# A change to a kernel

A Trainium2 kernel in Tile for eight cores. Each change is traced through the code before it is run; then its result is given, and at the end why.

## The inputs

From the reference program:

~~~python
kernel_name = 'mk_adaln_d1_jaxref_r4_f0587b'
~~~

The reference program's inputs, by name, type and shape, before any split over the cores:

~~~text
L0_attn_x: bfloat16 [4, 2048, 256]
L0_attn_Wq: bfloat16 [256, 256]
L0_attn_bq: bfloat16 [256]
L0_attn_Wk: bfloat16 [256, 256]
L0_attn_bk: bfloat16 [256]
L0_attn_Wv: bfloat16 [256, 256]
L0_attn_bv: bfloat16 [256]
L0_attn_Wo: bfloat16 [256, 256]
L0_attn_bo: bfloat16 [256]
L0_attn_rel_key: bfloat16 [512, 16]
L0_ffn_gate_w: bfloat16 [8, 256]
L0_ffn_gate_b: bfloat16 [8]
L0_ffn_w1: bfloat16 [8, 256, 256]
L0_ffn_b1: bfloat16 [8, 256]
L0_ffn_w2: bfloat16 [8, 256, 256]
L0_ffn_b2: bfloat16 [8, 256]
L0_ffn_w3: bfloat16 [8, 256, 256]
L0_ffn_b3: bfloat16 [8, 256]
L0_c: bfloat16 [4, 256]
L0_wmod: bfloat16 [256, 1536]
~~~

## The kernel

This version passes the check below. Lines that stand in the diff are not repeated here, as marked.

~~~python
from collections import deque
import concourse.bass as bass
import concourse.tile as tile
from concourse import mybir
AF = mybir.ActivationFunctionType
ALU = mybir.AluOpType
BF = mybir.dt.bfloat16
F32 = mybir.dt.float32
U32 = mybir.dt.uint32
I32 = mybir.dt.int32
PSUM = bass.MemoryType.PSUM
NT = 8
EPS = 1e-5
BIG = 3.0e38
def input_shard_spec():
    b = ("core_a", "core_b")
    return {"L0_attn_x": (b, None, None), "L0_c": (b, None)}
def bc(ap, axis, n):
    a = ap.unsqueeze(axis)
    shape = list(a.shape)
    shape[axis] = n
    return a.to_broadcast(shape)
def kernel(tc, ins, outs):
    nc = tc.nc
    V, S, G, PE = nc.vector, nc.scalar, nc.gpsimd, nc.tensor
    x = ins["L0_attn_x"]
    out = outs[0]
    rho_sp = nc.sync.partition_id() % 2
    rho_pool = nc.gpsimd.partition_id() % 2
    rho_dve = nc.vector.partition_id() % 2
    from contextlib import ExitStack
    with ExitStack() as es:
# ... lines 33 to 39 stand in the diff
            return psM.tile(shape, dt, name=name, tag="m")
        ev = [nc.dram_tensor(f"ev{t}", [128, 8, 256], BF) for t in range(NT)]
        cwd = [nc.dram_tensor(f"cwd{t}", [8, 128], BF) for t in range(NT)]
        es.enter_context(tc.manual_schedule(engines={PE.engine, S.engine, V.engine, G.engine}))
        xn = {}
        def load_x(t):
            a = wk.tile([128, 2, 256], BF, name="xn", tag="xn", bufs=3)
            nc.sync.dma_start(out=a[:], in_=x[0, 256 * t:256 * t + 256, :].rearrange("(b p) f -> p b f", p=128))
            xn[t] = a
        def load(nm, shape, src, pl=cst, eng=nc.sync, **kw):
            a = pl.tile(shape, BF, name=nm, **kw)
            eng.dma_start(out=a[:], in_=src)
            return a
# ... lines 53 to 66 stand in the diff
        stk = cst.tile([NB, 128], BF, name="stk")
        nc.sync.dma_start(out=stk[0:16, :], in_=ins["L0_ffn_b1"][:, :].rearrange("e (k p) -> (e k) p", p=128))
# ... lines 69 to 75 stand in the diff
        nc.sync.dma_start(
            out=xo[:].unsqueeze(2),
            in_=x[0].rearrange("(t n two) f -> n t two f", two=2, t=NT)[:, :, bass.ds(rho_sp, 1), :])
        load_x(2)
        gw = load("gw", [8, 256], ins["L0_ffn_gate_w"][:, :])
        gb8 = load("gb8", [128, 8], ins["L0_ffn_gate_b"][None, :].to_broadcast([128, 8]))
        W = {}
        for i in (1, 2, 3):
            W[i] = cst.tile([128, 8, 2, 256], BF, name=f"w{i}")
            for e in range(0, 8, 2):
                nc.sync.dma_start(out=W[i][:, e:e + 2],
                                  in_=ins[f"L0_ffn_w{i}"][e:e + 2].rearrange("e (k p) o -> p e k o", p=128))
        b3 = load("b3", [8, 256], ins["L0_ffn_b3"][:, :])
        def wmod(k, lo, n):
            assert lo % 512 + n <= 512
            return wmc[lo // 512][:, k, lo % 512:lo % 512 + n]
        idf = cst.tile([128, 128], F32, name="idf")
        V.memset(idf[:], 1.0)
        G.affine_select(out=idf[:], in_=idf[:], pattern=[[-1, 128]], compare_op=ALU.is_equal, fill=0.0,
                        base=0, channel_multiplier=1)
        idb = cst.tile([128, 128], BF, name="idb")
# ... lines 97 to 104 stand in the diff
        V.tensor_scalar(i2[:], ii[:], 4, 1, ALU.logical_shift_right, ALU.bitwise_and)
        par = cst.tile([128, 2], F32, name="par")
        for c in range(2):
            V.tensor_scalar(par[:, c:c + 1], i2[:], c, None, ALU.is_equal)
# ... lines 109 to 118 stand in the diff
            G.affine_select(out=W0[:], in_=W0[:], pattern=[[1, 130]], compare_op=ALU.is_ge, fill=0.0,
                            base=0, channel_multiplier=-1)
            G.tensor_copy(msk[:], W0[:, bass.ds(rho_pool, 64, 2)])
            for b0, b1 in ((0, 2), (2, 16)):
                G.memset(Vh[:, b0:b1, :, 16:17], 1.0)
                G.memset(Vh[:, b0:b1, 16, 0:16], 0.0)
            G.iota(iota8[:], pattern=[[1, 8]], base=0, channel_multiplier=0, allow_small_or_imprecise_dtypes=True)
        msk = cst.tile([128, 64], BF, name="msk")
        Kt = cst.tile([128, 2, 2048], BF, name="Kt")
        Vt = cst.tile([128, 16, 17 * 17], BF, name="Vt")
        Vh = Vt[:].rearrange("p b (h d) -> p b h d", d=17)
# ... lines 130 to 138 stand in the diff
                    PE.matmul(p[:, m:m + 1], wmod(k, lo + 128 * m, 128), silb[:, k:k + 1],
                              start=(k == 0), stop=(k == 1))
        def ln(srcs, dst, t0=False):
            nb = len(srcs)
            mv = wk.tile([128, nb, 2], F32, name="mv", tag="mv", bufs=3)
            for b in range(nb):
                st = wk.tile([128, 6], F32, name="st", tag="st", bufs=4)
                V.bn_stats(st[:], srcs[b])
                V.bn_aggr(mv[:, b, :], st[:])
            ve = wk.tile([128, nb], F32, name="ve", tag="ve", bufs=3)
            rs = wk.tile([128, nb], F32, name="rs", tag="rs", bufs=3)
            G.tensor_scalar(ve[:], mv[:, :, 1], EPS, None, ALU.add)
            G.tensor_tensor(rs[:], ve[:], mhalf[:, 0:nb], ALU.pow)
            def fin():
# ... lines 153 to 164 stand in the diff
            def a():
                if t + 2 < NT and t > 0:
                    load_x(t + 2)
                xh = wk.tile([128, 2, 256], BF, name="xh", tag="xh")
                st["fin"] = ln([xn[t][:, b, :] for b in range(2)], [xh[:, b, :] for b in range(2)])
                st["xh"] = xh
            def a2():
                st["fin"]()
            def b():
                xh = st["xh"]
                p = ps([128, 2, 2, 128], BF, name="pxT")
                for k in range(2):
                    for b in range(2):
                        PE.transpose(p[:, k, b, :], xh[:, b, 128 * k:128 * k + 128], idb[:])
                hT = wk.tile([128, 2, 256], BF, name="hT", tag="hT")
                for k in range(2):
                    src = p[:, k].rearrange("p b n -> p (b n)")
                    if first and k == 1:
                        S.activation(hT[:, k, :], src, AF.Identity, bias=mA[:, k:k + 1], scale=mA[:, 2 + k:3 + k])
                    else:
                        V.tensor_scalar(hT[:, k, :], src, mA[:, 2 + k:3 + k], mA[:, k:k + 1], ALU.mult, ALU.add)
                hq = wk.tile([128, 2, 128], BF, name="hq", tag="hq")
                V.tensor_copy(hq[:], hT[:, :, bass.ds(rho_dve, 128, 2)])
                st["hT"], st["hq"] = hT, hq
            def kk():
                hT = st["hT"]
                p = ps([128, 2, 256], name="pK")
                for j in range(2):
                    for k in range(2):
                        PE.matmul(p[:, j, :], Wk[:, k, 128 * j:128 * j + 128], hT[:, k, :],
                                  start=(k == 0), stop=(k == 1))
                if first:
                    S.copy(Kt[:, :, 256 * t:256 * t + 256], p[:])
                else:
# ... lines 199 to 218 stand in the diff
                for b in range(2):
                    for k in range(2):
# ... lines 221 to 262 stand in the diff
                def g():
# ... lines 264 to 282 stand in the diff
                p = ps([128, NB], BF, name="pst")
                PE.transpose(p[:], stk[:], idb[0:NB, 0:NB])
                bT = cst.tile([128, NB], BF, name="bT")
                V.tensor_copy(bT[:], p[:])
                D["bT"] = bT
                p = ps([128, 4], name="pmB")
                modmm(p, 768, 4)
                mB = cst.tile([128, 4], F32, name="mB")
                V.tensor_copy(mB[:, 0:2], p[:, 0:2])
                V.tensor_scalar(mB[:, 2:4], p[:, 2:4], 1.0, None, ALU.add)
                D["mB"] = mB
            def gate(nm, lo):
                def f():
                    p = ps([128, 256], name="pg")
                    for k in range(2):
                        PE.matmul(p[:], silb[:, k:k + 1].to_broadcast([128, 128]), wmod(k, lo, 256),
                                  start=(k == 0), stop=(k == 1))
                    s = wk.tile([128, 256], F32, name="gs", tag="gs", bufs=1)
                    V.tensor_scalar(s[:], p[:], 0.0, None, ALU.is_ge)
                    g = cst.tile([128, 256], F32, name=nm)
                    V.scalar_tensor_tensor(g[:], p[:], 0.25, s[:], ALU.max, ALU.mult)
                    V.tensor_scalar(s[:], p[:], 0.0, None, ALU.is_lt)
                    a = wk.tile([128, 256], F32, name="gabs", tag="gabs", bufs=1)
                    V.scalar_tensor_tensor(a[:], p[:], -0.25, s[:], ALU.min, ALU.mult)
                    G.tensor_tensor(g[:], g[:], a[:], ALU.add)
                    D[nm] = g
                return f
            def b():
                bT = D["bT"]
                p = ps([128, 256], name="pbo")
                for k in range(2):
                    PE.matmul(p[:], bT[:, 32 + k:33 + k].to_broadcast([128, 128]), Wo[:, k, :],
                              start=(k == 0), stop=(k == 1))
                s = wk.tile([128, 256], F32, name="bos", tag="gs", bufs=1)
                V.tensor_tensor(s[:], p[:], bo[:], ALU.add)
                D["gbo"] = cst.tile([128, 256], F32, name="gbo")
                V.tensor_tensor(D["gbo"][:], s[:], D["ga"][:], ALU.mult)
                p = ps([128, 2, 8], BF, name="pgw")
                for k in range(2):
                    PE.transpose(p[:, k, :], gw[:, 128 * k:128 * k + 128], idb[0:8, 0:8])
                D["gwT"] = cst.tile([128, 2, 8], F32, name="gwT")
                V.tensor_copy(D["gwT"][:], p[:])
            return [(a, .6), (gate("ga", 512), .3), (b, .4), (gate("gb", 1280), .3)]
        def late_moe():
            def a():
                bT = D["bT"]
                nb1 = cst.tile([128, 8, 2], BF, name="nb1")
                V.tensor_scalar(nb1[:].rearrange("p e k -> p (e k)"), bT[:, 0:16], -1.0, None, ALU.mult)
                D["nb1"] = nb1
                p = ps([128, 8, 2], name="pb2")
                for e in range(8):
                    for m in range(2):
                        for k in range(2):
                            PE.matmul(p[:, e, m:m + 1], W[2][:, e, k, 128 * m:128 * m + 128],
                                      bT[:, 2 * e + k:2 * e + k + 1], start=(k == 0), stop=(k == 1))
                b2p = cst.tile([128, 8, 2], F32, name="b2p")
                V.tensor_tensor(b2p[:].rearrange("p e m -> p (e m)"), p[:].rearrange("p e m -> p (e m)"),
                                bT[:, 16:32], ALU.add)
                nb2 = cst.tile([128, 8, 2], F32, name="nb2")
                V.tensor_scalar(nb2[:], b2p[:], -1.0, None, ALU.mult)
                D["nb2"] = nb2
                ZB = cst.tile([128, 8, 2, 8], BF, name="ZB")
                G.memset(ZB[:], 0.0)
                for e in range(8):
                    G.tensor_copy(ZB[:, e, :, e], b2p[:, e, :])
                D["ZB"] = ZB
            def b():
                p = ps([8, 256], name="pb3")
                for e in range(8):
                    for k in range(2):
                        PE.matmul(p[:], D["ZB"][:, e, k, :], W[3][:, e, k, :],
                                  start=(e == 0 and k == 0), stop=(e == 7 and k == 1))
                b3p = cst.tile([8, 256], BF, name="b3p")
                V.tensor_tensor(b3p[:], p[:], b3[:], ALU.add)
                D["b3p"] = b3p
            return [(a, 1.8), (b, 1.7)]
        X2, H2, CWB, CWT = {}, {}, {}, {}
        def post_tasks(t):
            st = {}
            def a():
                p = ps([128, 2, 2, 4, 32], BF, name="pOt")
                for m in range(4):
                    PE.transpose(p[:, m // 2, m % 2].rearrange("p r c -> p (r c)"), OT[t][:, m, :], idb[:])
                rl = wk.tile([128, 2, 2, 4], F32, name="rl", tag="rl")
                V.reciprocal(rl[:].rearrange("p c j r -> p (c j) r"), p[:, :, :, :, 16].rearrange("p c j r -> p (c j) r"))
                at = wk.tile([128, 2, 4, 2, 16], BF, name="at", tag="at")
                for j in range(2):
                    V.tensor_tensor(at[:, j].rearrange("p r c d -> p c r d"), p[:, :, j, :, 0:16],
                                    bc(rl[:, :, j], 3, 16), ALU.mult)
                st["at"] = at
                xb = wk.tile([128, 256], F32, name="xb", tag="xb")
                G.tensor_tensor(xb[:], xo[:, t, :], D["gbo"][:], ALU.add)
                st["xb"] = xb
            def b():
                af = st["at"][:].rearrange("p j r c d -> p (j r c d)")
                p = ps([128, 2, 128], BF, name="paT")
                for k in range(2):
                    PE.transpose(p[:, k, :], af[:, 128 * k:128 * k + 128], idb[:])
                aT = wk.tile([128, 2, 128], BF, name="aT", tag="aT")
                V.tensor_copy(aT[:], p[:])
                st["aT"] = aT
            def c():
                p = ps([128, 256], name="pWo")
                for k in range(2):
# ... lines 387 to 393 stand in the diff
                st["xh"] = xh
            def c2():
                st["fin"]()
            def d():
                p = ps([128, 2, 128], name="ph2")
                for k in range(2):
                    PE.transpose(p[:, k, :], st["xh"][:, 128 * k:128 * k + 128], idf[:])
                h32 = wk.tile([128, 2, 128], F32, name="h32", tag="h32")
# ... lines 402 to 409 stand in the diff
                for k in range(2):
                    PE.matmul(p[:], st["h32"][:, k, :], D["gwT"][:, k, :], start=(k == 0), stop=(k == 1))
                lg = wk.tile([128, 8], F32, name="lg", tag="lg")
                V.tensor_tensor(lg[:], p[:], gb8[:], ALU.add)
                mx = wk.tile([128, 8], F32, name="mx", tag="mx")
                V.max(mx[:], lg[:])
                nm = wk.tile([128, 1], F32, name="nm", tag="nm")
                V.tensor_scalar(nm[:], mx[:, 0:1], -1.0, None, ALU.mult)
                ix = wk.tile([128, 8], U32, name="ix", tag="ix")
                V.max_index(ix[:], mx[:], lg[:])
                ixf = wk.tile([128, 2], F32, name="ixf", tag="ixf")
                V.tensor_copy(ixf[:], ix[:, 0:2])
                ex = wk.tile([128, 8], F32, name="ex", tag="ex")
                sm = wk.tile([128, 1], F32, name="sm", tag="sm")
                S.activation(ex[:], lg[:], AF.Exp, bias=nm[:], accum_out=sm[:])
                st.update(ex=ex, sm=sm, ixf=ixf)
            def e2():
                ex, sm, ixf = st["ex"], st["sm"], st["ixf"]
                rc = wk.tile([128, 1], F32, name="rc", tag="rc")
                V.reciprocal(rc[:], sm[:])
                pr = wk.tile([128, 2], F32, name="pr", tag="pr")
                V.tensor_scalar(pr[:], ex[:, 0:2], rc[:], None, ALU.mult)
                c1 = wk.tile([128, 8], F32, name="c1", tag="c1")
                V.tensor_scalar(c1[:], iota8[:], ixf[:, 0:1], pr[:, 0:1], ALU.is_equal, ALU.mult)
                c2 = wk.tile([128, 8], F32, name="c2", tag="c2")
                V.tensor_scalar(c2[:], iota8[:], ixf[:, 1:2], pr[:, 1:2], ALU.is_equal, ALU.mult)
                cw = wk.tile([128, 8], BF, name="cw", tag="cw")
                V.tensor_tensor(cw[:], c1[:], c2[:], ALU.add)
                st["cw"] = cw
# ... lines 439 to 510 stand in the diff
        pr0[1][0]()
        p = ps([128, 4], name="pmA")
# ... lines 513 to 589 stand in the diff
            pv.popleft()[0]()
        while post or moe:
            if post:
                post.popleft()[0]()
            for _ in range(2):
                if moe:
                    moe.popleft()[0]()
        for f, _ in moe_tasks(NT - 1):
            f()
~~~

## The check

Each version is built for the chip and then run in the instruction-level simulator with its race detector on. The run must end, and the outputs must be finite and agree with the reference within bounds. A version can fail by a data race, a semaphore race, a deadlock, NaN or inf, wrong values, a read of memory that it has not written, or a refusal by the build. The simulator fills memory that was never written with NaN and refuses most reads of bytes that still belong to an earlier tile. Tile gives a tile its slot at its first write; tiles of one tag take their slots in the order in which the code first writes them, while other ready work may be reordered; a deadlock over slots is found when the kernel is built.

## Change 1, to the kernel above

~~~diff
--- before.py
+++ after.py
@@ -33,7 +33,8 @@
         pool = lambda name, bufs, **k: es.enter_context(tc.tile_pool(name=name, bufs=bufs, **k))
         cst = pool("cst", 1)
         wk = pool("wk", 2)
-        pp = pool("pp", 38)
+        pn = pool("pn", 2)
+        pf = pool("pf", 24)
         psS = pool("psS", 3, space=PSUM)
         psM = pool("psM", 2, space=PSUM)
         def ps(shape, dt=F32, name="m"):
@@ -53,14 +54,14 @@
         load_x(0)
         cT = load("cT", [128, 2], ins["L0_c"][0, :].rearrange("(k p) -> p k", p=128), eng=nc.scalar)
         wm_src = ins["L0_wmod"][:, :].rearrange("(k p) o -> p k o", p=128)
-        wmc = [load("wmod0", [128, 2, 512], wm_src[:, :, 0:512], pp, nc.scalar, tag="P")]
+        wmc = [load("wmod0", [128, 2, 512], wm_src[:, :, 0:512], pf, nc.scalar, tag="F")]
         rk = ins["L0_attn_rel_key"]
         rkt = load("rkt", [128, 4, 16], rk[:, :].rearrange("(b p) d -> p b d", p=128))
         R0 = load("R0", [128, 16], rk[0:1, :].to_broadcast([128, 16]))
         wsrc = lambda nm: ins["L0_attn_" + nm][:, :].rearrange("(k p) o -> p k o", p=128)
         Wk = load("Wk", [128, 2, 256], wsrc("Wk"))
         Wq = load("Wq", [128, 2, 256], wsrc("Wq"), eng=nc.scalar)
-        bqr = load("bqr", [1, 256], ins["L0_attn_bq"][None, :], eng=nc.scalar)
+        bqT = load("bqT", [128, 2], ins["L0_attn_bq"][:].rearrange("(j p) -> p j", p=128), eng=nc.scalar)
         Wv = load("Wv", [128, 2, 256], wsrc("Wv"))
         load_x(1)
         NB = 34
@@ -69,7 +70,7 @@
         nc.sync.dma_start(out=stk[16:32, :], in_=ins["L0_ffn_b2"][:, :].rearrange("e (k p) -> (e k) p", p=128))
         nc.sync.dma_start(out=stk[32:34, :], in_=ins["L0_attn_bv"][:].rearrange("(k p) -> k p", p=128))
         for i in (1, 2):
-            wmc.append(load(f"wmod{i}", [128, 2, 512], wm_src[:, :, 512 * i:512 * i + 512], pp, tag="P"))
+            wmc.append(load(f"wmod{i}", [128, 2, 512], wm_src[:, :, 512 * i:512 * i + 512], pf, tag="F"))
         Wo = load("Wo", [128, 2, 256], wsrc("Wo"))
         bo = load("bo", [128, 256], ins["L0_attn_bo"][None, :].to_broadcast([128, 256]))
         xo = cst.tile([128, NT, 256], BF, name="xo")
@@ -97,8 +98,6 @@
         G.tensor_copy(idb[:], idf[:])
         mhalf = cst.tile([128, 2], F32, name="mhalf")
         V.memset(mhalf[:], -0.5)
-        one1 = cst.tile([1, 1], BF, name="one1")
-        V.memset(one1[:], 1.0)
         ii = cst.tile([128, 1], I32, name="ii")
         G.iota(ii[:], pattern=[[0, 1]], base=0, channel_multiplier=1)
         i2 = cst.tile([128, 1], I32, name="i2")
@@ -109,10 +108,14 @@
         RTp = cst.tile([128, 832], BF, name="RTp")
         V.memset(RTp[:, 0:160], 0.0)
         V.memset(RTp[:, 672:832], 0.0)
-        psel = cst.tile([128, 2, 256], BF, name="psel")
-        nsel = cst.tile([128, 64, 2], BF, name="nsel")
-        V.tensor_copy(psel[:], bc(par[:], 2, 256))
-        V.tensor_copy(nsel[:], bc(par[:], 1, 64))
+        sel8 = cst.tile([128, 8, 8, 16], BF, name="sel8")
+        G.tensor_copy(sel8[:], bc(idb[:].rearrange("p (i d) -> p i d", d=16), 2, 8))
+        i3 = cst.tile([128, 1], I32, name="i3")
+        V.tensor_scalar(i3[:], ii[:], 4, None, ALU.logical_shift_right)
+        i4 = cst.tile([128, 16, 8], I32, name="i4")
+        G.iota(i4[:], pattern=[[0, 16], [1, 8]], base=0, channel_multiplier=0)
+        mask8 = cst.tile([128, 128], BF, name="mask8")
+        V.tensor_tensor(mask8[:], i3[:].to_broadcast([128, 128]), i4[:].rearrange("p a b -> p (a b)"), ALU.is_equal)
         def late_early():
             W0 = cst.tile([128, 130], F32, name="W0")
             G.memset(W0[:], 1.0)
@@ -130,9 +133,8 @@
         iota8 = cst.tile([128, 8], F32, name="iota8")
         silb = cst.tile([128, 2], BF, name="silb")
         mA = cst.tile([128, 4], F32, name="mA")
-        bqT = cst.tile([128, 4], F32, name="bqT")
         T = cst.tile([128, 768], BF, name="T")
-        QZ, B2 = {}, {}
+        QZ, B8 = {}, {}
         def modmm(p, lo, n):
             for m in range(n):
                 for k in range(2):
@@ -153,12 +155,6 @@
                 for b in range(nb):
                     V.tensor_scalar(dst[b], srcs[b], mv[:, b, 0:1], rs[:, b:b + 1], ALU.subtract, ALU.mult)
             return fin
-        Wqd = cst.tile([128, 2, 2, 8, 2, 16], BF, name="Wqd")
-        wqd = lambda k, m: Wqd[:, k].rearrange("p c a w d -> p (c a w d)")[:, 128 * m:128 * m + 128]
-        bqd = cst.tile([1, 2, 8, 2, 16], BF, name="bqd")
-        def dup(dst, src, eng):
-            for w in range(2):
-                eng(dst[:, :, :, w, :], src.rearrange("p (a c d) -> p c a d", c=2, d=16))
         def proj_tasks(t):
             st = {}
             first = t == 0
@@ -199,20 +195,27 @@
                     V.tensor_copy(Kt[:, :, 256 * t:256 * t + 256], p[:])
             def q():
                 hq = st["hq"]
-                p = ps([128, 2, 2, 128], name="pQ")
-                for m in range(4):
+                p = ps([128, 2, 128], name="pQ")
+                for j in range(2):
                     for k in range(2):
-                        PE.matmul(p[:, m // 2, m % 2, :], wqd(k, m), hq[:, k, :], start=(k == 0), stop=(k == 1))
-                Q = wk.tile([128, 2, 2, 128], BF, name="Q", tag="Q", bufs=1)
-                V.tensor_tensor(Q[:].rearrange("p c j n -> p (c j) n"), p[:].rearrange("p c j n -> p (c j) n"),
-                                bc(bqT[:], 2, 128), ALU.add)
+                        PE.matmul(p[:, j, :], Wq[:, k, 128 * j:128 * j + 128], hq[:, k, :], start=(k == 0), stop=(k == 1))
+                Q = wk.tile([128, 2, 128], BF, name="Q", tag="Q")
+                V.tensor_tensor(Q[:], p[:], bc(bqT[:], 2, 128), ALU.add)
+                st["Q"] = Q
                 QZ[t] = wk.tile([128, 2, 2, 128], BF, name="QZ", tag="QZ")
-                B2[t] = wk.tile([128, 2, 2, 128], BF, name="B2", tag="B2")
-                E = V
-                E.tensor_tensor(QZ[t][:].rearrange("p c j n -> p c (j n)"), Q[:].rearrange("p c j n -> p c (j n)"),
-                                psel[:], ALU.mult)
-                E.tensor_tensor(B2[t][:].rearrange("p c j n -> p (c j) n"), Q[:].rearrange("p c j n -> p (c j) n"),
-                                bc(nsel[:].rearrange("p a b -> p (a b)"), 1, 4), ALU.mult)
+                for c in range(2):
+                    V.tensor_scalar(QZ[t][:, c], Q[:], par[:, c:c + 1], None, ALU.mult)
+            def s8(r):
+                def f():
+                    if r == 0:
+                        B8[t] = wk.tile([128, 4, 2, 2, 128], BF, name="B8", tag="B8")
+                    p = ps([128, 2, 256], name="pS8")
+                    for c in range(2):
+                        PE.matmul(p[:, c, :], sel8[:, 2 * r + c].rearrange("p a d -> p (a d)"),
+                                  st["Q"][:].rearrange("p j n -> p (j n)"), start=True, stop=True)
+                    V.tensor_tensor(B8[t][:, r].rearrange("p c j n -> p (c j) n"),
+                                    p[:].rearrange("p c (j n) -> p (c j) n", j=2), bc(mask8[:], 1, 4), ALU.mult)
+                return f
             def v():
                 hT = st["hT"]
                 p = ps([128, 2, 256], name="pV")
@@ -221,42 +224,60 @@
                         PE.matmul(p[:, b, :], hT[:, k, 128 * b:128 * b + 128], Wv[:, k, :],
                                   start=(k == 0), stop=(k == 1))
                 V.tensor_copy(Vh[:, 2 * t:2 * t + 2, 0:16, 0:16], p[:].rearrange("p b (h d) -> p b h d", h=16))
-            return [(a, 0.0), (a2, 0.0), (b, 0.3), (kk, .45), (q, .45), (v, .45)]
-        P = {}
-        def scores(t, d):
-            us = [0, 1] if d <= 2 * t else [1]
-            near = d <= 4
-            s = [psS.tile([128, 2, 4, 2, 64], F32, name="s", tag="s") for _ in range(2)]
+            return [(a, 0.0), (a2, 0.0), (b, 0.3), (q, .25)], [(kk, .45), (s8(0), .23), (s8(1), .23), (v, .45), (s8(2), .23), (s8(3), .23)]
+        PN, PF = {}, {}
+        def steps(t):
+            nn = min(5, 2 * t + 1)
+            out = [("far", kb) for kb in range(2 * t - 4)]
+            out.append(("half", nn))
+            return out + [("near", d) for d in range(nn - 1, -1, -1)]
+        def scores(t, kind, i):
+            s = [psS.tile([128, 2, 4, 128], F32, name="s", tag="s") for _ in range(2)]
+            if kind == "far":
+                ops = [(i, slice(0, 128), slice(0, 128))]
+            else:
+                ops = [(2 * t + u - i, slice(64 * u, 64 * u + 64), slice(64 - 64 * u, 128 - 64 * u))
+                       for u in ([1] if kind == "half" else [1, 0])]
+            bias = kind == "near" or (kind == "half" and i <= 4)
             for j in range(2):
-                for u in us:
-                    kb = 2 * t + u - d
+                for kb, qs, os in ops:
                     for r in range(4):
-                        PE.matmul(s[r // 2][:, r % 2].rearrange("p (c j) u n -> p c j u n", c=2)[:, :, j, u, :],
+                        PE.matmul(s[r // 2][:, r % 2].rearrange("p (c j) n -> p c j n", c=2)[:, :, j, os],
                                   Kt[32 * r:32 * r + 32, j, 128 * kb:128 * kb + 128],
-                                  QZ[t][32 * r:32 * r + 32, :, j, 64 * u:64 * u + 64],
-                                  start=(j == 0 and u == us[0]), stop=not near, tile_position=(32 * r, 0),
+                                  QZ[t][32 * r:32 * r + 32, :, j, qs],
+                                  start=(j == 0 and kb == ops[0][0]), stop=not bias, tile_position=(32 * r, 0),
                                   skip_group_check=True)
-            if near:
-                u0 = us[0]
-                for a in range(32):
-                    w0 = 640 - 4 * a - 128 * d
+            if bias:
+                for a in range(8):
+                    w0 = 640 - 16 * a - 128 * i
                     for r in range(4):
-                        PE.matmul(s[r // 2][:, r % 2, :, u0:, 2 * a:2 * a + 2],
-                                  T[32 * r:32 * r + 32, w0:w0 + 128],
-                                  B2[t][32 * r:32 * r + 32].rearrange("p c j (u n) -> p (c j) u n", u=2)[:, :, u0:, 2 * a:2 * a + 2],
-                                  start=False, stop=True, tile_position=(32 * r, 0), skip_group_check=True)
-            P[t, d] = []
+                        o = s[r // 2][:, r % 2].rearrange("p m (u n) -> p m u n", u=2)
+                        b = B8[t][:, r].rearrange("p c j (u n) -> p (c j) u n", u=2)
+                        for u in ([1] if kind == "half" else [None]):
+                            if u is None:
+                                PE.matmul(o[:, :, :, 8 * a:8 * a + 8], T[:, w0:w0 + 128], b[:, :, ::-1, 8 * a:8 * a + 8],
+                                          start=False, stop=True, skip_group_check=True)
+                            else:
+                                PE.matmul(o[:, :, 0, 8 * a:8 * a + 8], T[:, w0:w0 + 128], b[:, :, 1, 8 * a:8 * a + 8],
+                                          start=False, stop=True, skip_group_check=True)
             for X in range(2):
-                pt = pp.tile([128, 2, 4, 2, 64], BF, name="P", tag="P")
-                if us[0] == 0:
-                    S.activation(pt[:].rearrange("p r j u n -> p (r j u n)"),
-                                 s[X][:].rearrange("p r j u n -> p (r j u n)"), AF.Exp, scale=0.25)
+                if kind == "far":
+                    pt = pf.tile([128, 8, 128], BF, name="F", tag="F")
+                    PF.setdefault((t, i), []).append(pt)
+                    S.activation(pt[:].rearrange("p a n -> p (a n)"), s[X][:].rearrange("p r m n -> p (r m n)"),
+                                 AF.Exp, scale=0.25)
+                    continue
+                if (t, X) not in PN:
+                    PN[t, X] = pn.tile([128, 8, 6 * 128], BF, name="N", tag="N")
+                dst = PN[t, X]
+                src = s[X][:].rearrange("p r m n -> p (r m) n")
+                if kind == "half":
+                    S.activation(dst[:, :, 128 * i + 64:128 * i + 128], src[:, :, 0:64], AF.Exp, scale=0.25)
                 else:
-                    S.activation(pt[:, :, :, 1, :], s[X][:, :, :, 1, :], AF.Exp, scale=0.25)
-                if d == 0:
-                    v = pt[:].rearrange("p r j u n -> p (r j u) n")
-                    V.tensor_tensor(v, v, bc(msk[:], 1, 16), ALU.mult)
-                P[t, d].append(pt)
+                    S.activation(dst[:, :, 128 * i + 64:128 * i + 192], src, AF.Exp, scale=0.25)
+                    if i == 0:
+                        v = dst[:, :, 64:192].rearrange("p a (u n) -> p a u n", u=2)
+                        V.tensor_tensor(v, v, bc(bc(msk[:], 1, 2), 1, 8), ALU.mult)
         OT = {}
         def pv_tasks(t):
             def f(m):
@@ -264,19 +285,24 @@
                     c, j = m // 2, m % 2
                     if m == 0:
                         OT[t] = wk.tile([128, 4, 128], BF, name="OT", tag="OT")
-                    o = ps([128, 2, 64], name="pO")
-                    for d in range(2 * t + 2):
-                        for u in ([0, 1] if d <= 2 * t else [1]):
-                            kb = 2 * t + u - d
-                            for r in range(4):
-                                h = 8 * j + 2 * r + c
-                                PE.matmul(o[32 * r:32 * r + 32, u, :], Vt[:, kb, 17 * h:17 * h + 32],
-                                          P[t, d][r // 2][:, r % 2, m, u, :],
-                                          start=(d == 0 and u == 0), stop=(kb == 0), tile_position=(0, 32 * r),
-                                          skip_group_check=True)
-                    V.tensor_copy(OT[t][:, m, :], o[:].rearrange("p u n -> p (u n)"))
+                    o = ps([128, 128], name="pO")
+                    top = 2 * t + 1
+                    for kb in range(top + 1):
+                        far = kb < 2 * t - 4
+                        qs = slice(64, 128) if kb == top else slice(0, 128)
+                        for r in range(4):
+                            h = 8 * j + 2 * r + c
+                            if far:
+                                mov = PF[t, kb][r // 2][:, 4 * (r % 2) + m, :]
+                            else:
+                                sl = top - kb
+                                mov = PN[t, r // 2][:, 4 * (r % 2) + m, 128 * sl + qs.start:128 * sl + 128]
+                            PE.matmul(o[32 * r:32 * r + 32, qs], Vt[:, kb, 17 * h:17 * h + 32], mov,
+                                      start=(kb == 0), stop=(kb >= top - 1), tile_position=(0, 32 * r),
+                                      skip_group_check=True)
+                    V.tensor_copy(OT[t][:, m, :], o[:])
                 return g
-            return [(f(m), .2 + .065 * (2 * t + 1.5)) for m in range(4)]
+            return [(f(m), .2 + .06 * (2 * t + 2)) for m in range(4)]
         D = {}
         def late_consts():
             def a():
@@ -387,7 +413,7 @@
                     PE.matmul(p[:], st["aT"][:, k, :], Wo[:, k, :], start=(k == 0), stop=(k == 1))
                 tmp = wk.tile([128, 256], F32, name="tmp", tag="tmp", bufs=1)
                 V.tensor_tensor(tmp[:], p[:], D["ga"][:], ALU.mult)
-                X2[t] = wk.tile([128, 256], F32, name="x2", tag="x2", bufs=4)
+                X2[t] = wk.tile([128, 256], F32, name="x2", tag="x2", bufs=6)
                 V.tensor_tensor(X2[t][:], tmp[:], st["xb"][:], ALU.add)
                 xh = wk.tile([128, 256], F32, name="xh2", tag="xh2")
                 st["fin"] = ln([X2[t][:]], [xh[:]])
@@ -402,8 +428,10 @@
                 for k in range(2):
                     V.tensor_scalar(h32[:, k, :], p[:, k, :], D["mB"][:, 2 + k:3 + k], D["mB"][:, k:k + 1],
                                     ALU.mult, ALU.add)
-                H2[t] = wk.tile([128, 2, 128], BF, name="h2T", tag="h2T", bufs=4)
-                V.tensor_copy(H2[t][:], h32[:])
+                g0, n, _ = grp[t]
+                if t == g0:
+                    H2[g0] = wk.tile([128, 2, 256], BF, name="h2T", tag="h2T", bufs=3)
+                G.tensor_copy(H2[g0][:, :, 128 * (t - g0):128 * (t - g0) + 128], h32[:])
                 st["h32"] = h32
             def e():
                 p = ps([128, 8], name="pgate")
@@ -439,72 +467,92 @@
             def f():
                 p = ps([8, 128], BF, name="pcw")
                 PE.transpose(p[:], st["cw"][:], idb[:])
-                CWT[t] = wk.tile([8, 128], BF, name="cwT", tag="cwT", bufs=4)
+                CWT[t] = wk.tile([8, 128], BF, name="cwT", tag="cwT", bufs=8)
                 V.tensor_copy(CWT[t][:], p[:])
-                CWB[t] = wk.tile([128, 8, 128], BF, name="cwb", tag="cwb", bufs=4)
+                g0, n, _ = grp[t]
+                if t == g0:
+                    CWB[g0] = wk.tile([128, 8, 256], BF, name="cwb", tag="cwb", bufs=2)
                 nc.sync.dma_start(out=cwd[t][:, :], in_=CWT[t][:])
-                nc.sync.dma_start(out=CWB[t][:], in_=cwd[t][:, :].unsqueeze(0).to_broadcast([128, 8, 128]))
+                nc.sync.dma_start(out=CWB[g0][:, :, 128 * (t - g0):128 * (t - g0) + 128],
+                                  in_=cwd[t][:, :].unsqueeze(0).to_broadcast([128, 8, 128]))
             return [(a, .4), (b, .2), (c, .3), (c2, 0.), (d, .5), (e, .2), (e2, 0.), (f, .1)]
-        def moe_tasks(t):
+        grp = {}
+        for g0, n in ((0, 2), (2, 2), (4, 2), (6, 1), (7, 1)):
+            for t in range(g0, g0 + n):
+                grp[t] = (g0, n, 2 // n)
+        def moe_tasks(t0):
+            _, n, ne = grp[t0]
+            nt = 128 * n
             h1, h2 = {}, {}
-            def l1(e2):
+            def layer(i, e0, src):
+                p = ps([128, ne, 2, nt], name=f"pl{i}")
+                for ee in range(ne):
+                    for m in range(2):
+                        for k in range(2):
+                            PE.matmul(p[:, ee, m, :], W[i][:, e0 + ee, k, 128 * m:128 * m + 128], src(ee, k),
+                                      start=(k == 0), stop=(k == 1))
+                return p[:].rearrange("p e m n -> p (e m) n")
+            def relu(dst, p, nb, e0):
+                V.tensor_tensor(dst[:].rearrange("p e m n -> p (e m) n"), p,
+                                bc(nb[:, e0:e0 + ne, :].rearrange("p e m -> p (e m)"), 2, nt), ALU.max)
+            def l1(e0):
                 def f():
-                    p = ps([128, 2, 2, 128], name="pl1")
-                    for ee in range(2):
-                        for m in range(2):
-                            for k in range(2):
-                                PE.matmul(p[:, ee, m, :], W[1][:, 2 * e2 + ee, k, 128 * m:128 * m + 128],
-                                          H2[t][:, k, :], start=(k == 0), stop=(k == 1))
-                    h1[e2] = wk.tile([128, 2, 2, 128], BF, name="h1", tag="h1", bufs=4)
-                    V.tensor_tensor(h1[e2][:].rearrange("p e m n -> p (e m) n"),
-                                    p[:].rearrange("p e m n -> p (e m) n"),
-                                    bc(D["nb1"][:, 2 * e2:2 * e2 + 2, :].rearrange("p e m -> p (e m)"), 2, 128), ALU.max)
+                    p = layer(1, e0, lambda ee, k: H2[t0][:, k, 0:nt])
+                    h1[e0] = wk.tile([128, ne, 2, nt], BF, name="h1", tag="h1", bufs=4)
+                    relu(h1[e0], p, D["nb1"], e0)
                 return f
-            def l2(e2):
+            def l2(e0):
                 def f():
-                    p = ps([128, 2, 2, 128], name="pl2")
-                    for ee in range(2):
-                        for m in range(2):
-                            for k in range(2):
-                                PE.matmul(p[:, ee, m, :], W[2][:, 2 * e2 + ee, k, 128 * m:128 * m + 128],
-                                          h1[e2][:, ee, k, :], start=(k == 0), stop=(k == 1))
-                    hh = wk.tile([128, 2, 2, 128], BF, name="hh", tag="hh", bufs=2)
-                    V.tensor_tensor(hh[:].rearrange("p e m n -> p (e m) n"),
-                                    p[:].rearrange("p e m n -> p (e m) n"),
-                                    bc(D["nb2"][:, 2 * e2:2 * e2 + 2, :].rearrange("p e m -> p (e m)"), 2, 128), ALU.max)
-                    h2[e2] = wk.tile([128, 2, 2, 128], BF, name="h2", tag="h2", bufs=6)
-                    G.tensor_tensor(h2[e2][:], hh[:], bc(CWB[t][:, 2 * e2:2 * e2 + 2, :], 2, 2), ALU.mult)
+                    p = layer(2, e0, lambda ee, k: h1[e0][:, ee, k, :])
+                    hh = wk.tile([128, ne, 2, nt], BF, name="hh", tag="hh", bufs=2)
+                    relu(hh, p, D["nb2"], e0)
+                    h2[e0] = wk.tile([128, ne, 2, nt], BF, name="h2", tag="h2", bufs=9)
+                    G.tensor_tensor(h2[e0][:], hh[:], bc(CWB[t0][:, e0:e0 + ne, 0:nt], 2, 2), ALU.mult)
                 return f
             st = {}
-            def l3():
-                p = ps([128, 256], name="pl3")
-                for e in range(8):
-                    for k in range(2):
-                        PE.matmul(p[:], h2[e // 2][:, e % 2, k, :], W[3][:, e, k, :],
-                                  start=(e == 0 and k == 0), stop=False)
-                PE.matmul(p[:], CWT[t][:], D["b3p"][:], start=False, stop=True)
-                y = wk.tile([128, 256], F32, name="y", tag="y", bufs=1)
-                V.tensor_tensor(y[:], p[:], D["gb"][:], ALU.mult)
-                mine = wk.tile([128, 256], BF, name="mine", tag="mine")
-                V.tensor_tensor(mine[:], y[:], X2[t][:], ALU.add)
-                st["mine"] = mine
-            def send():
-                inc = cc.remote_dma_broadcast_einops(ev[t][:, :, :], st["mine"][:], remote_sem=cc.sems[t],
-                                                     repeat="R p f -> p R f" if False else "R p f -> S p R f")
-                cc.wait_inc(cc.sems[t], inc, acquire=[ev[t][:, :, :]])
-                nc.sync.dma_start(
-                    out=out[:, 256 * t:256 * t + 256, :].rearrange("b (p r) f -> p b r f", r=2),
-                    in_=ev[t][:, :, :].rearrange("p (b r) f -> p b r f", r=2))
+            def l3(t, part):
+                ts = slice(128 * (t - t0), 128 * (t - t0) + 128)
+                def f():
+                    if part == 0:
+                        st[t] = ps([128, 256], name="pl3")
+                    p = st[t]
+                    for e in range(4 * part, 4 * part + 4):
+                        for k in range(2):
+                            PE.matmul(p[:], h2[e // ne * ne][:, e % ne, k, ts], W[3][:, e, k, :],
+                                      start=(e == 0 and k == 0), stop=False)
+                    if part == 0:
+                        return
+                    PE.matmul(p[:], CWT[t][:], D["b3p"][:], start=False, stop=True)
+                    y = wk.tile([128, 256], F32, name="y", tag="y", bufs=1)
+                    V.tensor_tensor(y[:], p[:], D["gb"][:], ALU.mult)
+                    mine = wk.tile([128, 256], BF, name="mine", tag="mine")
+                    V.tensor_tensor(mine[:], y[:], X2[t][:], ALU.add)
+                    st["mine", t] = mine
+                return f
+            def send(t):
+                def f():
+                    inc = cc.remote_dma_broadcast_einops(ev[t][:, :, :], st["mine", t][:], remote_sem=cc.sems[t],
+                                                         repeat="R p f -> S p R f")
+                    cc.wait_inc(cc.sems[t], inc, acquire=[ev[t][:, :, :]])
+                    nc.sync.dma_start(
+                        out=out[:, 256 * t:256 * t + 256, :].rearrange("b (p r) f -> p b r f", r=2),
+                        in_=ev[t][:, :, :].rearrange("p (b r) f -> p b r f", r=2))
+                return f
             C = .46
-            return [(l1(0), C), (l1(1), C), (l1(2), C), (l2(0), C), (l1(3), C), (l2(1), C), (l2(2), C), (l2(3), C),
-                    (l3, 1.8), (send, 0.)]
+            E = list(range(0, 8, ne))
+            q = [(l1(E[0]), C), (l1(E[1]), C)]
+            for i in range(2, len(E)):
+                q += [(l1(E[i]), C), (l2(E[i - 2]), C)]
+            q += [(l2(E[-2]), C), (l2(E[-1]), C)]
+            for t in range(t0, t0 + n):
+                q += [(l3(t, 0), .9), (l3(t, 1), .95), (send(t), 0.)]
+            return q
         th = cst.tile([128, 2], F32, name="th")
         S.activation(th[:], cT[:], AF.Tanh, scale=0.5)
-        for k in range(2):
-            dup(Wqd[:, k], Wq[:, k, :], S.copy)
-        dup(bqd[:], bqr[:], G.tensor_copy)
         sil = cst.tile([128, 2], F32, name="sil")
         pr0, pr1 = proj_tasks(0), proj_tasks(1)
+        pr0, qr0 = pr0
+        pr1, qr1 = pr1
         pr0[0][0]()
         V.tensor_scalar(sil[:], th[:], 1.0, 0.5, ALU.add, ALU.mult)
         V.tensor_tensor(silb[:], sil[:], cT[:], ALU.mult)
@@ -513,77 +561,89 @@
         modmm(p, 0, 4)
         V.tensor_copy(mA[:, 0:2], p[:, 0:2])
         V.tensor_scalar(mA[:, 2:4], p[:, 2:4], 1.0, None, ALU.add)
-        NTd = pp.tile([128, 4, 8, 16], BF, name="NTd", tag="P")
+        NTd = wk.tile([128, 4, 8, 16], BF, name="NTd", tag="NTd", bufs=1)
         V.tensor_tensor(NTd[:], bc(rkt[:], 2, 8), bc(bc(R0[:], 1, 8), 1, 4), ALU.subtract)
-        pr0[2][0]()
         p = ps([128, 4, 128], BF, name="pT")
         for b in range(4):
             PE.transpose(p[:, b, :], NTd[:, b].rearrange("p a d -> p (a d)"), idb[:])
         S.copy(RTp[:, 160:672], p[:].rearrange("p b n -> p (b n)"))
+        for c in range(8):
+            nc.sync.dma_start(out=T[16 * c:16 * c + 16, :],
+                              in_=RTp[16 * c:16 * c + 16, bass.ds(31 - 2 * c - rho_sp, 768)])
+        pr0[2][0]()
         pr0[3][0]()
-        p = ps([128, 4], name="pbq")
-        for m in range(4):
-            PE.matmul(p[:, m:m + 1], bqd[:].rearrange("p c a w d -> p (c a w d)")[:, 128 * m:128 * m + 128], one1[:],
-                      start=True, stop=True)
-        V.tensor_copy(bqT[:], p[:])
-        pr0[4][0]()
-        Tm = pp.tile([128, 768], BF, name="Tm", tag="P")
-        V.tensor_scalar(Tm[:], RTp[:, bass.ds(31 - rho_dve, 768)], par[:, 0:1], None, ALU.mult)
-        V.scalar_tensor_tensor(T[:], RTp[:, bass.ds(29 - rho_dve, 768)], par[:, 1:2], Tm[:], ALU.mult, ALU.add)
+        qr0[0][0]()
+        for i in (1, 2, 4, 5):
+            qr0[i][0]()
         pr1[0][0]()
         late_early()
         cc = es.enter_context(tc.collective(replica_groups=[list(range(8))], shared_outs=[ev[t][:, :, :] for t in range(NT)], sems=NT))
-        moe, pv, post, proj, late = deque(), deque(), deque(), deque(), deque()
-        proj.append(pr0[5])
+        moe, pv, post, proj, proj2, late = deque(), deque(), deque(), deque(), deque(), deque()
+        proj2.append(qr0[3])
         proj.extend(pr1[1:])
-        SLOT = 1.95
+        pend2 = qr1
+        SLOT = 2.0
         for t in range(NT):
-            n = 2 * t + 2
+            todo = steps(t)
+            nfar = max(0, 2 * t - 4)
             if t > 0:
                 pv.extend(pv_tasks(t - 1))
                 post.extend(post_tasks(t - 1))
+                if t > 1:
+                    proj2.extend(pend2)
+                    pend2 = []
                 if t + 1 < NT:
-                    proj.extend(proj_tasks(t + 1))
+                    a, b = proj_tasks(t + 1)
+                    proj.extend(a)
+                    if t > 1:
+                        pend2 = b
+                    else:
+                        proj.extend(b)
+            else:
+                proj.extend(pend2)
+                pend2 = []
             if t == 1:
                 late.extend(late_consts())
             if t == 2:
                 late.extend(late_moe())
-            for d in range(n):
-                scores(t, d)
-                left = n - d
-                budget = SLOT - (1.06 if d <= 4 else .33)
-                used = 0.0
-                def run(q):
-                    nonlocal used
-                    f, c = q.popleft()
-                    f()
-                    used += c
+            def run(q):
+                f, c = q.popleft()
+                f()
+                used[0] += c
+            for i, (kind, arg) in enumerate(todo):
+                used = [0.0]
+                if kind != "far":
+                    while pv:
+                        run(pv)
+                if kind == "near" or (kind == "half" and arg <= 4):
+                    while proj2 and t > 0:
+                        run(proj2)
+                scores(t, kind, arg)
+                left = len(todo) - i
+                budget = SLOT - {"far": .35, "half": .35, "near": 1.4}[kind]
+                for _ in range(-(-len(proj2) // max(1, nfar + 1 - i))):
+                    run(proj2)
+                if pv:
+                    run(pv)
+                    while pv and used[0] + pv[0][1] < budget:
+                        run(pv)
                 for _ in range(-(-len(proj) // left)):
                     run(proj)
-                if pv:
-                    run(pv)
-                    while pv and used + pv[0][1] < budget:
-                        run(pv)
-                elif post and not (late and t == 1):
+                if post and not pv and not (late and t == 1):
                     run(post)
                     if len(post) > left:
                         run(post)
                 if late:
                     run(late)
-                while moe and used + .5 * moe[0][1] < budget:
+                while moe and used[0] + .5 * moe[0][1] < budget:
                     run(moe)
-                    if post and not pv and used < budget and len(post) > left:
+                    if post and not pv and used[0] < budget and len(post) > left:
                         run(post)
-            while proj:
-                run(proj)
-            while pv:
-                run(pv)
-            while late:
-                run(late)
-            while post:
-                run(post)
-            if t > 0:
-                moe.extend(moe_tasks(t - 1))
+            for q in (proj, pv, late, post):
+                while q:
+                    run(q)
+            if t > 0 and grp[t - 1][0] + grp[t - 1][1] == t:
+                moe.extend(moe_tasks(grp[t - 1][0]))
         pv.extend(pv_tasks(NT - 1))
         post.extend(post_tasks(NT - 1))
         while pv:
~~~

### Trace

1. The diff, hunk by hunk.
 - Pool `pp` (38) becomes `pn` (2) and `pf` (24); `wmod` tiles take tag "F".
 - `bqT` becomes a DMA load [128,2]; `bqr`, `one1`, `psel`, `nsel`, `Wqd`, `bqd` go.
 - `sel8`, `i3`, `i4`, `mask8` are new.
 - `q` is rewritten, `s8` is new, and `proj_tasks` returns two lists.
 - `scores` is rewritten around far/half/near steps and `PN`/`PF`; `pv_tasks` follows.
 - `x2`, `h2T`, `cwT`, `cwb`, `h2` change buffer counts; MoE runs in groups; `l3` splits in two.
 - `T` is filled by eight DMAs; the main loop's queues change.

2. Queries. `Q` holds rows 16*(2r+c)+d in the `Wq` order, the order `Kt` has from `Wk`. `QZ[t][:, c]` multiplies by `par[:, c]`, which is (p>>4)&1 == c, so a 32-row group r keeps head 2r+c. `pQ` is 1 KiB of PSUM; `bqT` is DMA-written before use. Layout agrees with `h = 8 * j + 2 * r + c`.

3. Bias operands. `sel8[:, 2r+c]` viewed as [128,128] gives out[(a,d), n] = Q[16(2r+c)+d, n]. `mask8` is p>>4 == n%8, from `i4` with step 1 over 8. Row block c' of `T` is `RTp` shifted by 31-2c'-rho, and w0 = 640-16a-128i. Query n = 8a+c' has true offset 16a+2c'+rho, so the shift matches. Bounds: smallest start 31-14-1 = 16, largest end 31+768 = 799 of 832. w0 goes from 640-112-512 = 16 to 640, with reads ending at 768. All of `RTp` is written (0:160, 160:672, 672:832), and eight DMAs fill `T`'s 128 rows before the scores. Nothing is out of range.

4. PSUM in `scores`. Is a bank shared by different row tiles? `s` is [128,2,4,128] fp32, two banks, and r%2 picks the bank, so each of four r values has its own. The first QK matmul (j = 0, u = 1) has start set; the rest find clear bits and overwrite, then the bias adds. The Trainium skill's PSUM page says first_mm clears the bank's bits, and groups follow in program order. The bias matmul uses all 128 rows, including row tile r. In a half step only columns 0:64 are written, and only `src[:, :, 0:64]` is read. The reversed `b[:, :, ::-1, ...]` pairs u = 1 with columns 0:64. Its lowering is not printed, a small risk.

5. `PN` indices. near i writes columns 128i+64 to 128i+192: u = 1 of slot i and u = 0 of slot i+1. half nn writes slot nn's upper half. pv reads sl = top-kb.
 - t = 0: nn = 1; kb = 0 reads slot 1 in full (half 1 and near 0); kb = 1 reads slot 0 from column 64.
 - t = 1: nn = 3, slots 0 to 3.
 - t = 7: nn = 5, kb 10 to 15 in slots 5 to 0, far kb 0 to 9.
 The never-written columns 0:64 are not read. The causal mask covers 64:192, both halves of i = 0. `o` starts with kb = 0 over all 128 columns, since top is at least 1.

6. Slots of `PN`. Both slots serve one t. Could the next t's first write wait for a pv issued later? `if kind != "far":` drains `pv` before the half step, so the readers precede it. Closed by that loop.

7. Slots of `F`. t = 6 leaves 8*2 = 16 tiles. At t = 7 each pv task costs .2+.06*14 = 1.04, and the budget is 1.65, so one runs per far step. All four read every far tile, so release follows the fourth. Steps 0 to 3 add 8 tiles before it: 16+8 = 24, exactly the count. At t = 6 it is 12+8 = 20. The `wmod` tiles were last used in the t = 1 gates. It fits with zero spare.

8. Task order. Can `kk` or `s8` come after its reader? For t >= 3 they sit in `proj2`, drained before the first near step; half 5 reads kb = 2t-4, an older tile, and needs no bias. For tiles 1 and 2 they run in `proj`, drained at slot end. `qr0[0]` and indices 1, 2, 4, 5 run before t = 0, and `v` runs from `proj2` at step 0. `hT`, `Q`, `B8` have two buffers; live ones are t and t+1.

9. `l3` holds a `psM` slot across tasks. With two slots, do later tiles block? Tile takes slots from a free pool, every other task frees each tile it takes before the next, and only one `pl3` is open at a time as `moe` is a queue. The second slot cycles, so no cycle forms.

10. MoE lifetimes. `h2` has 9 and a pair group needs 8; `h1` has 4 and at most 3 live. `(e // ne) * ne` matches the keys. For n = 1 only 0:128 of `H2` and `CWB` is written and read. `H2[6]` needs `H2[0]` freed in slot 7; by budgets slot 3 runs about 5 tasks, slot 4 about 9, slot 5 about 14, over the 22 of group 0. `X2[7]` needs `X2[1]`, also past. `H2[7]` needs group 2's l1 tasks, issued in slots 6 and 7. `CWB` waits fall on DMAs; no compute of an earlier group depends on them.

11. SBUF. Approximate bytes from the visible tiles:
 - `cst`: 24576 weights, 8192 `Kt`, 9248 `Vt`, 4096 `xo`, 4096 projections, about 14000 others, in all about 64300.
 - `wk`: `B8` 8192, `cwb` 8192, `h2` 9216, `x2` 6144, `h1` 4096, `xn` and `h2T` 3072 each, the rest about 30000, in all about 72000.
 - `pn` 24576, `pf` 49152.
 The sum is about 210000 against about 208 KiB. It appears to fit, with some 3 KiB left; exact padding and reserves are not shown.

12. Forecast. The riskiest new accesses are the shared-column `PN` windows, closed by `sl = top - kb` with the pv drain, and the `F` count, closed at exactly 24. What remains is the tight SBUF sum and the negative step, either of which would be a build refusal. No fault follows from the printed lines, so a pass is expected.

Verdict before the run: it passes the check (chance of passing: 71 in 100).

### Result

The version passed the check.

## Why change 1 passed

A near version deadlocked:

~~~text
concourse.bass_interp.DeadlockException: Deadlock detected!
Tile x2_3073 (needed by I-3074, InstTensorTensor from kernel.py::417) is waiting for a slot of tag 'x2' (without tag= or offset=, a tile's tag is its name) of pool 'wk' (bufs=4); all of that tag's slots are held by x2_1142, x2_1742, x2_2347, x2_863.
If the tiles on a line above must be live at the same time, raise bufs= for their tag or give some of them another tag.
Core 0, ins I-3078, InstBNStats from kernel.py::148 deadlocked waiting for instruction I-3074, InstTensorTensor from kernel.py::417 to complete in instruction I-3078
[cut]
~~~

From that version to this one:

~~~diff
--- before.py
+++ after.py
@@ -414,5 +414,5 @@
                 tmp = wk.tile([128, 256], F32, name="tmp", tag="tmp", bufs=1)
                 V.tensor_tensor(tmp[:], p[:], D["ga"][:], ALU.mult)
-                X2[t] = wk.tile([128, 256], F32, name="x2", tag="x2", bufs=4)
+                X2[t] = wk.tile([128, 256], F32, name="x2", tag="x2", bufs=6)
                 V.tensor_tensor(X2[t][:], tmp[:], st["xb"][:], ALU.add)
                 xh = wk.tile([128, 256], F32, name="xh2", tag="xh2")
@@ -468,5 +468,5 @@
                 p = ps([8, 128], BF, name="pcw")
                 PE.transpose(p[:], st["cw"][:], idb[:])
-                CWT[t] = wk.tile([8, 128], BF, name="cwT", tag="cwT", bufs=4)
+                CWT[t] = wk.tile([8, 128], BF, name="cwT", tag="cwT", bufs=8)
                 V.tensor_copy(CWT[t][:], p[:])
                 g0, n, _ = grp[t]
~~~

The near version broke on the lifetime of `X2`. `X2[t]` is written in post task `c` and last read in `l3(t, 1)` by `V.tensor_tensor(mine[:], y[:], X2[t][:], ALU.add)`. Grouping delays that read: tiles 0 and 1 enter `moe` only at the end of slot 2, and `l3(0, 1)` is the 18th of group 0's 22 tasks.

Counting the printed budgets, slots 3 and 4 run 5 and 9 tasks and slot 5 runs 3 more before `c` of tile 4. So `X2[4]` is written after 17 tasks, with `X2[0]` to `X2[3]` live. With `bufs=4` the add that fills `X2[4]` stands on the Vector engine ahead of the add that would free `X2[0]`. The message shows this: `x2_3073` waits, four tiles hold every slot. Their being tiles 0 to 3 is inferred from the count.

`bufs=6` lets `X2[4]` and `X2[5]` be written without any release. `X2[6]`, in slot 7, needs `X2[0]`, which `l3(0, 1)` frees in slot 5. The diff also raises `cwT` from 4 to 8, a tag the message does not name: by the same count `CWT[4]` is written in `f` after 24 tasks, past `l3(0, 1)`, so the `x2` line is the one that removes this fault. The rule, from the message and Tile's slot behaviour: the release must not be queued behind the write waiting for it. In the earlier kernel each tile's MoE tasks were queued one slot after its scores, with no group to wait for.

The trace in hindsight. Step 10 decided it: it names the `x2` reuse and tests it by task counts. Two statements in it are off. First, "slot 5 about 14" recounts to 12, so 5 + 9 + 12 = 26, still past the 22. Second, group 2's `l1` tasks are issued in slots 5 and 6 by this count, not in slots 6 and 7; they still come before `H2[7]`, which is written after the last slot. The step checks `X2[7]` against `X2[1]` but leaves out `X2[6]`, which needs `X2[0]` in slot 7; that also closes. Step 7's 16 + 8 = 24 recounts correctly.

Step 11 rested on tiles partly left out and an approximate sum; step 4 left the lowering of `::-1` open. The pass settles that the build accepts both, and that no slot cycle occurs. It settles nothing about the chip.

To carry over. When work is grouped so that a tile's last read moves to a later task, count by the queue budgets how many tiles of that tag are written before the first release is issued, and compare that with `bufs`.
